# A change to a kernel

A Trainium2 kernel in raw Bass. Each change is traced through the code before it is run; then its result is given, and at the end why.

## The inputs

From the reference program:

~~~python
kernel_name = 'mk_adj_ffn_d1_adj_r2_e1c5f3'
_drawn_inputs = setup_inputs
def setup_inputs(seed: int=0):
    np.random.seed(seed)
    _w = jnp.asarray
    def _rec_inputs():
        import jax
        import jax.numpy as jnp
        _gk = jax.random.key(seed)
        x = -0.0002928 + 1 * jax.random.normal(jax.random.fold_in(_gk, 1), (4096, 256), jnp.float32)
        _w = (1.0 + jnp.arange(4096, dtype=jnp.float32)) ** (-0.5)
        _w = _w / _w.mean()
        _pij = jnp.clip(0.000976562 * _w[:, None] * _w[None, :], 0.0, 1.0)
        _a = jax.random.uniform(jax.random.fold_in(_gk, 2), (4096, 4096)) < _pij
        _a = jnp.logical_or(_a, jnp.eye(4096, dtype=bool))
        _af = _a.astype(jnp.float32)
        _af = _af * jax.random.uniform(jax.random.fold_in(_gk, 3), (4096, 4096), jnp.float32, 0.05, 1)
        adj = _af
        return (x, adj)
    x, adj = _rec_inputs()
    def _L0_gnn_setup():
        import jax, jax.numpy as jnp
        import numpy as np
        N = 4096
        IN_C = 256
        OUT_C = 256
        key = jax.random.key(seed)
        k1, k2, k3 = jax.random.split(key, 3)
        x = jax.random.normal(k1, (N, IN_C), dtype=jnp.float32)
        adj = jax.random.uniform(k2, (N, N), dtype=jnp.float32)
        w = jax.random.uniform(k3, (IN_C, OUT_C), dtype=jnp.float32)
        return {'x': x, 'adj': adj, 'w': w}
    _L0_gnn_all = _L0_gnn_setup()
    _L0_gnn_in = {k: v for k, v in _L0_gnn_all.items() if k in ('w',)}
    del _L0_gnn_all
    def _L0_ffn_setup():
        import jax, jax.numpy as jnp
        import numpy as np
        B, S, H, E, K = (8, 2048, 256, 8, 2)
        key = jax.random.key(seed)
        ks = jax.random.split(key, 7)
        s_h = 1.0 / np.sqrt(H)
        s_2h = 1.0 / np.sqrt(2 * H)
        return {'x': jax.random.normal(ks[0], (B, S, H), dtype=jnp.float32), 'gate_w': jax.random.uniform(ks[1], (H, E), minval=-s_h, maxval=s_h, dtype=jnp.float32), 'gate_b': jax.random.uniform(ks[2], (E,), minval=-s_h, maxval=s_h, dtype=jnp.float32), 'w1': jax.random.uniform(ks[3], (E, H, 2 * H), minval=-s_h, maxval=s_h, dtype=jnp.float32), 'b1': jax.random.uniform(ks[4], (E, 2 * H), minval=-s_h, maxval=s_h, dtype=jnp.float32), 'w2': jax.random.uniform(ks[5], (E, 2 * H, H), minval=-s_2h, maxval=s_2h, dtype=jnp.float32), 'b2': jax.random.uniform(ks[6], (E, H), minval=-s_2h, maxval=s_2h, dtype=jnp.float32)}
    _L0_ffn_all = _L0_ffn_setup()
    _L0_ffn_in = {k: v for k, v in _L0_ffn_all.items() if k in ('gate_w', 'gate_b', 'w1', 'b1', 'w2', 'b2')}
    del _L0_ffn_all
    return {'x': x, 'adj': adj, 'L0_gnn_w': _L0_gnn_in['w'], 'L0_ffn_gate_w': _L0_ffn_in['gate_w'], 'L0_ffn_gate_b': _L0_ffn_in['gate_b'], 'L0_ffn_w1': _L0_ffn_in['w1'], 'L0_ffn_b1': _L0_ffn_in['b1'], 'L0_ffn_w2': _L0_ffn_in['w2'], 'L0_ffn_b2': _L0_ffn_in['b2']}
def setup_inputs(seed=0):
    import zlib
    import numpy as np
    out = dict(_drawn_inputs(seed))
    spreads = {}
    factors = {'L0_ffn_gate_b': 3.717, 'L0_ffn_b1': 8.0, 'L0_ffn_b2': 7.128}
    for name, (base, spread) in spreads.items():
        noise = np.random.default_rng([zlib.crc32(name.encode()), seed]).standard_normal(out[name].shape)
        drawn = base * np.exp(spread * noise) if base else spread * noise
        out[name] = jnp.asarray(drawn.astype(out[name].dtype))
    for name, factor in factors.items():
        out[name] = (out[name] * factor).astype(out[name].dtype)
    return out
~~~

## The kernel

This version passes the check below. Parts that the changes do not touch are left out, as marked.

~~~python
from contextlib import ExitStack
import concourse.bass as bass
from concourse import mybir
F32 = mybir.dt.float32
F32R = mybir.dt.float32r
BF16 = mybir.dt.bfloat16
I32 = mybir.dt.int32
U32 = mybir.dt.uint32
ALU = mybir.AluOpType
ACT = mybir.ActivationFunctionType
AX = mybir.AxisListType
P = 128
N = 4096
C = 256
KC = C // P
NT = N // P
BW = 512
SUB = BW // P
NB = N // BW
NPAIR = NB // 2
PT = 2 * SUB
RING = 4
EARLY = 6
SUM_LAG = 3
YT = 2
NY = NT // YT
EPS = 1e-5
E = 8
F = 512
KF = F // P
SLOTS = 2 * NT + E - 1
PAD_ROW = 2 * N
FAR = 3.0e38
CW = 2 * NT
WIDTHS = dict(ident=P, before=P, lane=P, tile=SLOTS, expert=E, step=NT, column=CW, row=1)
DEG, BOTH, PROD = "deg", "both", "prod"
def plan():
# ... lines 38 to 40 left out
    for t in range(NPAIR):
        both = [(BOTH, jp, t, s) for jp in range(t) for s in range(4)]
        if t < 2:
            before = spread(both, left[:4]) + left[4:] if t else left
        else:
            before = spread(both[:-4], left) + both[-4:]
        ahead = deg[t + 1]
        now = (4, len(ahead) // 2, len(ahead), 0)[t]
        after = spread([(PROD, t, ip, s) for ip in range(t + 1) for s in range(4)], ahead[:now])
# ... lines 50 to 52 left out
def spread(pieces, others):
    out, k = [], 0
    for n, piece in enumerate(pieces):
        out.append(piece)
        while k < len(others) and (k + 1) * len(pieces) <= (n + 1) * len(others):
            out.append(others[k])
            k += 1
    return out
def const_slices():
    at, out = 0, {}
    for name, width in WIDTHS.items():
        out[name] = slice(at, at + width)
        at += width
    return out, at
class Chain:
    def __init__(self, eng, sem):
        self.eng, self.sem, self.n = eng, sem, 0
    def step(self, ins):
        self.n += 1
        ins.then_inc(self.sem, 1)
        self.eng.wait_ge(self.sem, self.n)
class Block:
    def __init__(self, n, kind, t, jp, ip, s, n_deg, n_both, n_prod):
        self.n, self.kind, self.t, self.jp, self.ip, self.s = n, kind, t, jp, ip, s
        self.j, self.strip, self.i = 2 * jp + s % 2, s // 2, 2 * ip + s // 2
        self.slot, self.load = n % RING, n // RING + 1
        self.multiplies = kind != DEG
        self.n_deg, self.n_both, self.n_prod = n_deg, n_both, n_prod
        self.halved = kind == DEG and ip == 0
# ... lines 82 to 96 left out
def graph_layer(nc, ctx, x, adj, adj_rows, w, gate_w, gate_b, const, rows, consts, at_const, acc, lg,
                weights):
    steps = blocks_of(plan())
    every = [b for step in steps for part in step for b in part]
    at = {b.n: b for b in every}
    last_t = NPAIR - 1
    def sb(name, shape, dt=F32):
        return ctx.enter_context(nc.sbuf_tensor(name, shape, dt))
    def ps(name, shape):
        return ctx.enter_context(nc.psum_tensor(name, shape, F32))
    def sem(name):
        return ctx.enter_context(nc.semaphore(name))
    w1r, w1l, w2l = weights.w1r, weights.w1l, weights.w2l
    zr = w1r.rearrange("p e k f -> p (e k f)").rearrange("p (t c) -> p t c", c=C)
    zl = w1l.rearrange("p e k f -> p (e k f)").rearrange("p (t c) -> p t c", c=C)
# ... lines 112 to 137 left out
    early = [raw[:, (tail_slot + 1 + n // 2) % RING, 2 * (n % 2):2 * (n % 2) + 2, :].rearrange("p a i -> p (a i)")
             for n in range(EARLY)]
    xh = [sum_v[:, k // 2, k % 2, :] for k in range(4)]
    xht = [sum_p[:, k // 2, k % 2, :] for k in range(4)]
# ... lines 142 to 200 left out
    BP = PT // YT
    adj_rows_v = adj_rows.rearrange("(b r p) (jp j) -> b jp p r j", r=2, p=P, jp=NPAIR)
    def rows_added(b):
        return [p.n_prod for p in every if p.kind == PROD and p.t == last_t][0] // 2 + b * YT // SUB + 1
    def n_both(t):
        return sum(b.kind == BOTH for b in every if b.t <= t)
    def n_sums(t):
        return max(b.n_deg + 1 for b in every if b.kind == DEG and b.ip == t)
    block = ctx.enter_context(nc.Block())
    @block.sync
    def _(sp):
        def load_x(t):
            sp.dma_start(acc[:, t * PT:(t + 1) * PT, :], x_pair[t]).then_inc(x_loaded[t], 16)
        def store_rows(pair):
            for q in range(BP):
                b = pair * BP + q
                sp.wait_ge(xh_ready, b + 1)
                sp.dma_start(rows_v[b], xh[q].rearrange("p (t c) -> p t c", t=YT)).then_inc(rows_stored[q], 16)
        load_x(0)
        sp.dma_start(w_raw[:, :, :], w.rearrange("(k p) c -> p k c", p=P)).then_inc(w_loaded, 16)
        sp.dma_start(consts[:, :], const).then_inc(const_loaded, 16)
        for b in every:
            if b.n >= RING:
                old = at[b.n - RING]
                if old.kind == DEG:
                    sp.wait_ge(summed_a, old.n_deg + 1)
                if old.kind == BOTH:
                    sp.wait_ge(summed_v, old.n_both + 1)
                    sp.wait_ge(summed_p, old.n_both + 1)
                if old.multiplies:
                    sp.wait_ge(a_low, old.n_prod + 1)
            if b.kind == DEG:
                sp.dma_start(raw[:, b.slot, :, :].rearrange("p (r a) j -> p r (a j)", r=2),
                             adj_rows_v[b.ip * SUB + b.s, b.jp]).then_inc(raw_loaded[b.slot], 16)
            else:
                sp.dma_start(raw[:, b.slot, :, :], adj[b.j, b.i]).then_inc(raw_loaded[b.slot], 16)
            if b.n in (0, 1, 2):
                load_x(b.n + 1)
            if b.n == RING:
                sp.dma_start(gw[:, :, :], gate_w.rearrange("(k p) e -> p k e", p=P)).then_inc(gate_loaded, 16)
                sp.dma_start(gb[:, 0, :], gate_b.partition_broadcast(P)).then_inc(gate_loaded, 16)
            if b.kind == PROD and b.t == last_t and b.ip >= 2 and b.s == 3:
                store_rows(b.ip - 2)
        sp.wait_ge(a_low, every[-4].n_prod + 1)
        sp.dma_start(x_end.rearrange("p a i -> p (a i)").rearrange("p (t c) -> p t c", c=C), x_pair[last_t]
                     ).then_inc(x_end_loaded, 16)
        store_rows(NPAIR - 2)
        sp.wait_ge(block_done, every[-1].n_prod + 1)
        for n in range(EARLY):
            weights.load(sp, n, early[n])
        store_rows(NPAIR - 1)
        for q in range(4):
            sp.wait_ge(rows_stored[q], 16 * NPAIR)
    @block.gpsimd
    def _(pool):
        pool.memset(ones[:, :], 1.0).then_inc(ones_set, 1)
        def halve(b):
            pool.wait_ge(raw_loaded[b.slot], 16 * b.load)
            halves = raw[:, b.slot, :, :].rearrange("p (r a) j -> p r a j", r=2)
            pool.tensor_tensor(halves[:, :, 0, :], halves[:, :, 0, :], halves[:, :, 1, :], ALU.add
                               ).then_inc(halved, 1)
        def sum_block(b):
            pool.wait_ge(raw_loaded[b.slot], 16 * b.load)
            out = sum_p[:, b.strip, :, :]
            src = raw[:, b.slot, 2:4, :]
            if b.n_both:
                pool.wait_ge(summed_p, b.n_both)
            if b.jp == 0 and b.s % 2 == 0:
                if b.ip > 1:
                    pool.wait_ge(folded, b.ip - 1)
                pool.tensor_copy(out, src).then_inc(summed_p, 1)
            else:
                pool.tensor_tensor(out, out, src, ALU.add).then_inc(summed_p, 1)
            if b.n_both + 1 == n_both(b.t):
                pool.wait_ge(summed_p, b.n_both + 1)
                pool.tensor_tensor(sum_p[:, :, 0, :], sum_p[:, :, 0, :], sum_p[:, :, 1, :], ALU.add
                                   ).then_inc(folded_p, 1)
        for b in every:
            if b.halved:
                halve(b)
            if b.kind == BOTH:
                sum_block(b)
        def load_x(b):
            if b >= 2:
                pool.wait_ge(relu_added, b - 1)
            pool.dma_start(xe[b % 2].rearrange("p (t c) -> p t c", t=YT), x_v[b]).then_inc(xe_loaded[b % 2], 16)
        pool.wait_ge(z_added, NPAIR)
        load_x(0)
        load_x(1)
        for b in range(NY - BP):
            pool.wait_ge(xe_loaded[b % 2], 16 * (b // 2 + 1))
            pool.wait_ge(e_ready, b + 1)
            for n in range(b * YT, (b + 1) * YT):
                last = pool.tensor_scalar(acc[:, n, :], acc[:, n, :], 0.0, dinv[:, n:n + 1], ALU.max, ALU.mult)
            last.then_inc(relu_made, 1)
            pool.wait_ge(relu_made, b + 1)
            a = acc[:, b * YT:(b + 1) * YT, :].rearrange(flat)
            pool.tensor_tensor(a, a, xe[b % 2], ALU.add).then_inc(relu_added, 1)
            if b + 2 < NY - BP:
                load_x(b + 2)
        for n in range(EARLY):
            weights.low_part(pool, n, early[n])
    @block.scalar
    def _(act):
        def xt_high_part(b):
            act.wait_ge(xt_made, b + 1)
            if b >= 2:
                act.wait_ge(y_made, b - 1)
            act.activation(xtr[:, b % 2, :], ps_x[:, b % 2, :], ACT.Copy).then_inc(xt_high, 1)
        def y_high_part(b):
            act.wait_ge(y_made, b + 1)
            act.activation(zr[:, b * YT:(b + 1) * YT, :].rearrange(flat), ps_y[:, b % 2, :],
                           ACT.Copy).then_inc(y_high, 1)
        def a_high_part(b):
            act.wait_ge(raw_loaded[b.slot], 16 * b.load)
            if b.n_prod >= 2:
                act.wait_ge(block_done, b.n_prod - 1)
            act.activation(ar[:, b.n_prod % 2, :, :], raw[:, b.slot, :, :], ACT.Copy).then_inc(a_high, 1)
        def sum_rows(b):
            if b.halved:
                act.wait_ge(halved, b.n_deg + 1)
            else:
                act.wait_ge(raw_loaded[b.slot], 16 * b.load)
            for k in range(2):
                tile = b.ip * PT + b.s * 2 + k
                half = raw[:, b.slot, 2 * k:2 * k + (1 if b.halved else 2), :]
                last = act.activation(half, half, ACT.Copy, accum_out=sum_a[:, tile, b.jp:b.jp + 1])
            last.then_inc(summed_a, 1)
        def degree_root(t):
            act.wait_ge(deg_inv, t + 1)
            act.activation(rs[:, 1, :], rs[:, 0, :], ACT.Sqrt).then_inc(deg_root, 1)
        def z_high_part(t):
            act.wait_ge(dinv_ready, t + 1)
            for i in range(PT):
                n = t * PT + i
                last = act.activation(zr[:, n, :], z[:, i, :], ACT.Copy, scale=dinv[:, n:n + 1])
                if i % SUB == SUB - 1:
                    last.then_inc(z_high, 1)
        def exps(b):
            act.wait_ge(acc_added, rows_added(b))
            e, used = (ee[b % 2], b - 1) if b < NY - BP else (ee_end[b % BP], NY - BP)
            if b >= 2:
                act.wait_ge(x2_ready, used)
            for i in range(YT):
                n = b * YT + i
                last = act.activation(e[:, i * C:(i + 1) * C], acc[:, n, :], ACT.Exp, scale=dinv[:, n:n + 1])
            last.then_inc(e_ready, 1)
        def row_root(pair, inv, root):
            act.wait_ge(inv, pair + 1)
            act.activation(rs[:, 1, :], rs[:, 0, :], ACT.Sqrt).then_inc(root, 1)
        def turned_rows(pair, batches):
            for q in batches:
                b = pair * BP + q
                act.wait_ge(xh_turned, b + 1)
                if pair:
                    act.wait_ge(logits_made, b - BP + 1)
                act.activation(xht[q], ps_x[:, q % 2, :], ACT.Copy).then_inc(xht_ready, 1)
        act.wait_ge(w_loaded, 16)
        act.activation(wr[:, :, :], w_raw[:, :, :], ACT.Copy).then_inc(w_high, 1)
        first = list(steps[0][0])
        row_root(0, var_inv, var_root)
        for b in range(1, NY + 2):
# ... lines 363 to 368 left out
            if b >= SUM_LAG and first:
                sum_rows(first.pop(0))
        while first:
            sum_rows(first.pop(0))
        for t, (before, after) in enumerate(steps):
            for b in before if t else ():
                if b.kind == DEG:
                    sum_rows(b)
                else:
                    a_high_part(b)
            degree_root(t)
            if t < 2:
                a_high_part(after[0])
            z_high_part(t)
            for b in after[1 if t < 2 else 0:]:
                if b.kind == DEG:
                    sum_rows(b)
# ... lines 386 to 391 left out
                if last_rows and pair and b.s >= 2:
                    turned_rows(pair - 1, (0, 1) if b.s == 2 else (2, 3))
                a_high_part(b)
                if last_rows and b.s == 0:
# ... lines 396 to 401 left out
        for q in range(BP):
            exps(last_t * BP + q)
        for n in range(EARLY):
            weights.high_part(act, n, early[n])
        row_root(last_t, var2_inv, var2_root)
        turned_rows(last_t, range(BP))
    @block.vector
    def _(dve):
        chain = Chain(dve, v_step)
        step = chain.step
        def newton(out, a, r, tmp, ready=None):
            step(dve.tensor_tensor(tmp, r, r, ALU.mult))
            step(dve.tensor_tensor(tmp, tmp, a, ALU.mult))
            step(dve.tensor_scalar(tmp, tmp, -0.5, 1.5, ALU.mult, ALU.add))
            last = dve.tensor_tensor(out, r, tmp, ALU.mult)
            if ready:
                last.then_inc(ready, 1)
            else:
                step(last)
        def statistics(t, tiles):
            for i in tiles:
                last = dve.bn_stats(stats[:, i, :], acc[:, t * PT + i, :])
            return last
        def variances(t, inv):
            for i in range(PT):
                last = dve.bn_aggr(mv[:, t * PT + i, :], stats[:, i, :])
            step(last)
            step(dve.tensor_scalar(rs[:, 2, :], mv[:, t * PT:(t + 1) * PT, 1], EPS, None, ALU.add))
            dve.reciprocal(rs[:, 0, :], rs[:, 2, :]).then_inc(inv, 1)
        def deviations(t, root):
            dve.wait_ge(root, t + 1)
            newton(rstd[:, t * PT:(t + 1) * PT], rs[:, 2, :], rs[:, 1, :], rs[:, 0, :], rstd_ready)
        def normalise(b):
            dve.wait_ge(rstd_ready, b // BP + 1)
            for i in range(b * YT, (b + 1) * YT):
                last = dve.tensor_scalar(acc[:, i, :], acc[:, i, :], mv[:, i, 0:1], rstd[:, i:i + 1],
                                         ALU.subtract, ALU.mult)
            last.then_inc(xn_ready, 1)
        def xt_low_part(b):
            dve.wait_ge(xt_high, b + 1)
            dve.tensor_tensor(xtl[:, b % 2, :], ps_x[:, b % 2, :], xtr[:, b % 2, :].bitcast(F32),
                              ALU.subtract).then_inc(xt_low, 1)
        def y_low_part(b):
            dve.wait_ge(y_high, b + 1)
            rows_ = slice(b * YT, (b + 1) * YT)
            dve.tensor_tensor(zl[:, rows_, :].rearrange(flat), ps_y[:, b % 2, :],
                              zr[:, rows_, :].rearrange(flat).bitcast(F32), ALU.subtract).then_inc(y_low, 1)
        def sum_block(b):
            dve.wait_ge(raw_loaded[b.slot], 16 * b.load)
            out = sum_v[:, b.strip, :, :]
            src = raw[:, b.slot, 0:2, :]
            if b.n_both:
                dve.wait_ge(summed_v, b.n_both)
            if b.jp == 0 and b.s % 2 == 0:
                if b.t > 1:
                    dve.wait_ge(deg_made, b.t - 1)
                dve.tensor_copy(out, src).then_inc(summed_v, 1)
            else:
                dve.tensor_tensor(out, out, src, ALU.add).then_inc(summed_v, 1)
        def fold(t):
            dve.wait_ge(summed_v, n_both(t))
            step(dve.tensor_tensor(sum_v[:, :, 0, :], sum_v[:, :, 0, :], sum_v[:, :, 1, :], ALU.add))
            dve.wait_ge(folded_p, t)
            dve.tensor_tensor(sum_v[:, :, 0, :], sum_v[:, :, 0, :], sum_p[:, :, 0, :], ALU.add).then_inc(folded, 1)
        pending = []
        strips = [0]
        def add_strip():
            b = pending.pop(0)
            dve.wait_ge(block_done, b.n_prod + 1)
            if strips[0]:
                dve.wait_ge(acc_added, strips[0])
            strips[0] += 1
            out = acc[:, b.i * SUB:(b.i + 1) * SUB, :]
            if b.kind == BOTH and b.jp == 0:
                dve.tensor_copy(out, ps_prod[:, b.strip, :, :]).then_inc(acc_added, 1)
            else:
                dve.tensor_tensor(out, ps_prod[:, b.strip, :, :], out, ALU.add).then_inc(acc_added, 1)
        def a_low_part(b):
            dve.wait_ge(a_high, b.n_prod + 1)
            k = b.n_prod % 2
            dve.tensor_tensor(al[:, k, :, :], raw[:, b.slot, :, :], ar[:, k, :, :].bitcast(F32),
                              ALU.subtract).then_inc(a_low, 1)
            if pending and pending[0].n_prod + 2 <= b.n_prod:
                add_strip()
            if b.s % 2 == 1:
                pending.append(b)
        def z_whole(t):
            pair = slice(t * PT, (t + 1) * PT)
            if t:
                dve.wait_ge(z_added, t)
            step(dve.tensor_tensor(z[:, :, :], zr[:, pair, :].bitcast(F32), zl[:, pair, :].bitcast(F32), ALU.add))
        def degrees(t):
            dve.wait_ge(summed_a, n_sums(t))
            step(dve.tensor_reduce(rs[:, 2, :], sum_a[:, t * PT:(t + 1) * PT, t:], AX.X, ALU.add))
            step(dve.tensor_scalar(rs[:, 2, :], rs[:, 2, :], 1.0, None, ALU.add))
            if t:
                dve.wait_ge(deg_made, t)
                step(dve.tensor_tensor(rs[:, 2, :], rs[:, 2, :], ps_x[:, 0, 0:PT], ALU.add))
            dve.reciprocal(rs[:, 0, :], rs[:, 2, :]).then_inc(deg_inv, 1)
            dve.wait_ge(deg_root, t + 1)
            newton(dinv[:, t * PT:(t + 1) * PT], rs[:, 2, :], rs[:, 1, :], rs[:, 0, :], dinv_ready)
        def z_low_part(t):
            for half in range(2):
                dve.wait_ge(z_high, 2 * t + half + 1)
                for i in range(half * SUB, (half + 1) * SUB):
                    n = t * PT + i
                    last = dve.scalar_tensor_tensor(zl[:, n, :], z[:, i, :], dinv[:, n:n + 1],
                                                    zr[:, n, :].bitcast(F32), ALU.mult, ALU.subtract)
                last.then_inc(z_low, 1)
        def add_z(t):
            if strips[0]:
                dve.wait_ge(acc_added, strips[0])
            for i in range(PT):
                n = t * PT + i
                if t:
                    last = dve.scalar_tensor_tensor(acc[:, n, :], z[:, i, :], dinv[:, n:n + 1], acc[:, n, :],
                                                    ALU.mult, ALU.add)
                else:
                    last = dve.tensor_scalar(acc[:, n, :], z[:, i, :], dinv[:, n:n + 1], None, ALU.mult)
            last.then_inc(z_added, 1)
            dve.wait_ge(z_added, t + 1)
        def x2(b):
            a = acc[:, b * YT:(b + 1) * YT, :].rearrange(flat)
            e = ee[b % 2]
            if b < NY - BP:
                dve.wait_ge(relu_added, b + 1)
            else:
                dve.wait_ge(relu_end, b - (NY - BP) + 1)
                e = ee_end[b % BP]
            dve.scalar_tensor_tensor(a, e, 1.0, a, ALU.min, ALU.add).then_inc(x2_ready, 1)
        def relu_x(b):
            a = acc[:, b * YT:(b + 1) * YT, :].rearrange(flat)
            dve.wait_ge(e_ready, b + 1)
            for n in range(b * YT, (b + 1) * YT):
                last = dve.tensor_scalar(acc[:, n, :], acc[:, n, :], 0.0, dinv[:, n:n + 1], ALU.max, ALU.mult)
            step(last)
            dve.tensor_tensor(a, a, x_end[:, b % BP, :], ALU.add).then_inc(relu_end, 1)
        def normalise_rows(pair):
            dve.wait_ge(rstd_ready, NPAIR + pair + 1)
            for q in range(BP):
                b = pair * BP + q
                if pair:
                    dve.wait_ge(rows_stored[q], 16 * pair)
                    dve.wait_ge(xh_turned, b - BP + 1)
                for i in range(YT):
                    n = b * YT + i
                    last = dve.tensor_scalar(xh[q][:, i * C:(i + 1) * C], acc[:, n, :], mv[:, n, 0:1],
                                             rstd[:, n:n + 1], ALU.subtract, ALU.mult)
                last.then_inc(xh_ready, 1)
        def variances2(pair):
            dve.wait_ge(x2_ready, (pair + 1) * BP)
            step(statistics(pair, range(PT)))
            variances(pair, var2_inv)
# ... lines 555 to 583 left out
        for t, (before, after) in enumerate(steps):
            z_whole(t)
            if t:
# ... lines 587 to 590 left out
                if before[-1].multiplies:
# ... lines 592 to 594 left out
                    for b in both[-2:]:
                        a_low_part(b)
                else:
                    for b in both[-2:]:
                        sum_block(b)
# ... lines 600 to 637 left out
    def _(pe):
        def transposes(b):
            pe.wait_ge(xn_ready, b + 1)
            if b >= 2:
                pe.wait_ge(xt_low, b - 1)
            for i in range(YT):
                for k in range(KC):
                    at_ = (i * KC + k) * P
                    last = pe.transpose(ps_x[:, b % 2, at_:at_ + P], acc[:, b * YT + i, k * P:(k + 1) * P], ident)
            last.then_inc(xt_made, 1)
# ... lines 648 to 679 left out
        def degrees(t):
            pe.wait_ge(folded, t)
            for i in range(PT):
                part = sum_v[:, i // SUB, 0, i % SUB * P:(i % SUB + 1) * P]
                last = pe.matmul(ps_x[:, 0, i:i + 1], part, ones[:, :], start=True, stop=True)
            last.then_inc(deg_made, 1)
        def turn_rows(first, batches):
            for q in batches:
                pe.wait_ge(xh_ready, first + (q + 1))
                if q >= 2:
                    pe.wait_ge(xht_ready, first + (q - 1))
                for m in range(YT * KC):
                    last = pe.transpose(ps_x[:, q % 2, m * P:(m + 1) * P], xh[q][:, m * P:(m + 1) * P], ident)
                last.then_inc(xh_turned, 1)
        def row_logits(first, batches):
            for q in batches:
                pe.wait_ge(xht_ready, first + (q + 1))
                for i in range(YT):
                    out = ps_y[:, 0, bass.ds((first + q) * (YT * E) + i * E, E)]
                    for k in range(KC):
                        m = i * KC + k
                        last = pe.matmul(out, xht[q][:, m * P:(m + 1) * P], gw[:, k, :],
                                         start=(k == 0), stop=(k == KC - 1), skip_group_check=True)
                last.then_inc(logits_made, 1)
        def logits_step(first, s):
            if s:
                row_logits(first, (2 * s - 2, 2 * s - 1))
            if s < 2:
                turn_rows(first, (2 * s, 2 * s + 1))
# ... lines 709 to 717 left out
        for t, (before, after) in enumerate(steps):
# ... lines 719 to 723 left out
            if t:
                base = lower[-4].n_prod
                inside = before[-1].multiplies
                product_group(base, base // 2 - 1, (t - 1) * PT,
                              lambda s: degrees(t) if s == 1 and inside else None)
                if not inside:
                    degrees(t)
            base = [b for b in after if b.multiplies][0].n_prod
            pe.wait_ge(z_low, 2 * t + 1)
            product_group(base, base // 2 - 1 if t else None, t * PT,
                          lambda s: pe.wait_ge(z_low, 2 * t + 2) if s == 0 else None)
            if 0 < t < last_t:
                with pe.Fori(0, t) as g:
# ... lines 737 to 746 left out
class Weights:
    COUNT = 2 * E
    def __init__(self, nc, ctx, w1, w2):
        self.nc, self.ctx, self.w1, self.w2 = nc, ctx, w1, w2
        self.w1r, self.w1l = self.tensor("w1r", KC, F), self.tensor("w1l", KC, F)
        self.w2r, self.w2l = None, self.tensor("w2l", KF, C)
        self.loaded = [ctx.enter_context(nc.semaphore(f"weights_loaded{n}")) for n in range(self.COUNT)]
        self.high_ready = ctx.enter_context(nc.semaphore("weights_high_ready"))
        self.low_ready = ctx.enter_context(nc.semaphore("weights_low_ready"))
    def tensor(self, name, chunks, width):
        return self.ctx.enter_context(self.nc.sbuf_tensor(name, [P, E, chunks, width], F32R))
    def parts(self, n):
        high, low = (self.w1r, self.w1l) if n < E else (self.w2r, self.w2l)
        return high[:, n % E].rearrange("p k f -> p (k f)"), low[:, n % E].rearrange("p k f -> p (k f)")
    def load(self, sp, n, buffer):
        src = self.w1[n] if n < E else self.w2[n - E]
        sp.dma_start(buffer.rearrange("p (k f) -> p k f", f=src.shape[1]), src.rearrange("(k p) f -> p k f", p=P)
                     ).then_inc(self.loaded[n], 16)
    def high_part(self, act, n, buffer):
        act.wait_ge(self.loaded[n], 16)
        act.activation(self.parts(n)[0], buffer, ACT.Copy).then_inc(self.high_ready, 1)
    def low_part(self, pool, n, buffer):
        high, low = self.parts(n)
        pool.wait_ge(self.high_ready, n + 1)
        pool.tensor_tensor(low, buffer, high.bitcast(F32), ALU.subtract).then_inc(self.low_ready, 1)
def route(nc, ctx, weights, b1, consts, at, lg, wts, ids, dst, tile_expert, b1a, b1_loaded):
    def sb(name, shape, dt=F32):
        return ctx.enter_context(nc.sbuf_tensor(name, shape, dt))
    def ps(name, shape):
        return ctx.enter_context(nc.psum_tensor(name, shape, F32))
    def sem(name):
        return ctx.enter_context(nc.semaphore(name))
    STAGES = 4
    stage = [b1a[:, 2 * k:2 * k + 2, :].rearrange("p e f -> p (e f)") for k in range(STAGES)]
    GROUP = 8
    ps_cnt = ps("ps_cnt", [P, NT, E])
    ps_tot = ps("ps_tot", [P, NT, E])
    ps_ids = ps("ps_ids", [P, 2, SLOTS])
    v_chain = sem("v_chain2")
    equal_ready = sem("equal_ready")
    row_ready = sem("row_ready")
    diff_ready = sem("diff_ready")
    exp_ready = sem("exp_ready")
    mask_ready = sem("mask_ready")
    counts_ready = sem("counts_ready")
    hot_ready = sem("hot_ready")
    hot_used = sem("hot_used")
    l2 = sb("l2", [P, NT, E])
    cand = sb("cand", [P, NT, E])
    hot1 = sb("hot1", [P, NT, E])
    hot2 = sb("hot2", [P, NT, E])
    mask = sb("mask", [P, NT, E])
    col = sb("col", [P, 8, NT])
    tot = sb("tot", [P, E, NT])
    keep = sb("keep", [P, E, NT])
    incl = sb("incl", [P, E, NT])
    ex = sb("ex", [P, 6, E])
    ti = sb("ti", [P, SLOTS, E])
    tf = sb("tf", [P, SLOTS])
    pos = sb("pos", [P, CW])
    pos_i = sb("pos_i", [P, 2, CW], I32)
    pos_f = sb("pos_f", [P, 2, CW])
    pos_b = sb("pos_b", [P, 2, CW], BF16)
    hot_r = sb("hot_r", [P, 2, GROUP, P], BF16)
    equal = sb("equal", [P, 2, GROUP, SLOTS], BF16)
    hot_q = sb("hot_q", [P, 2, GROUP, 2, SLOTS], BF16)
    ones = sb("ones2", [P, P])
    lane_b = sb("lane_b", [P, P], BF16)
    tile_b = sb("tile_b", [P, SLOTS], BF16)
    column_b = sb("column_b", [P, CW], BF16)
    v = incl[:, :, :].rearrange("p e t -> p (e t)")[:, 0:SLOTS]
    pad = tot[:, :, :].rearrange("p e t -> p (e t)")[:, 0:SLOTS]
    ones2_set = sem("ones2_set")
    def K(name):
        return consts[:, at[name]]
    block = ctx.enter_context(nc.Block())
    @block.gpsimd
    def _(pool):
        pool.memset(ones[:, :], 1.0).then_inc(ones2_set, 1)
        pool.memset(keep[:, :, :], 1.0).then_inc(ones2_set, 1)
        pool.wait_ge(ones2_set, 2)
        pool.memset(keep[:, :, 0:1], 0.0).then_inc(ones2_set, 1)
        for n in range(EARLY, Weights.COUNT):
            weights.low_part(pool, n, stage[n % STAGES])
    @block.sync
    def _(sp):
        for n in range(EARLY, Weights.COUNT):
            if n >= EARLY + STAGES:
                sp.wait_ge(weights.low_ready, n - STAGES + 1)
            weights.load(sp, n, stage[n % STAGES])
        sp.wait_ge(weights.low_ready, Weights.COUNT)
        sp.dma_start(b1a[:, :, :], b1.rearrange("e f -> (e f)").partition_broadcast(P)).then_inc(b1_loaded, 16)
    @block.scalar
    def _(act):
        act.wait_ge(diff_ready, 1)
        act.activation(col[:, 3, :], col[:, 2, :], ACT.Exp).then_inc(exp_ready, 1)
        matrices = list(range(EARLY, Weights.COUNT))
        for g in range(CW // GROUP):
            for n in matrices[:2 if g < 2 else 1]:
                weights.high_part(act, matrices.pop(0), stage[n % STAGES])
            act.wait_ge(equal_ready, g + 1)
            if g >= 2:
                act.wait_ge(hot_used, g - 1)
            act.activation(hot_q[:, g % 2, :, 1, :], equal[:, g % 2], ACT.Copy, scale=K("row")
                           ).then_inc(row_ready, 1)
        for n in matrices:
            weights.high_part(act, n, stage[n % STAGES])
    @block.vector
    def _(dve):
        ch = Chain(dve, v_chain)
        step = ch.step
        def over_e(ap):
            return ap.unsqueeze(2).broadcast_to([P, NT, E])
        def over_t(ap):
            return ap.unsqueeze(1).broadcast_to([P, NT, E])
        dve.tensor_copy(lane_b[:, :], K("lane"))
        dve.tensor_copy(column_b[:, :], K("column"))
        step(dve.tensor_copy(tile_b[:, :], K("tile")))
        idx = over_t(K("expert"))
        def pick(src, top, hot):
            step(dve.tensor_reduce(top, src, AX.X, ALU.max))
            step(dve.tensor_tensor(cand[:, :, :], src, over_e(top), ALU.is_equal))
            step(dve.scalar_tensor_tensor(cand[:, :, :], cand[:, :, :], -float(E), idx, ALU.mult, ALU.add))
            step(dve.tensor_reduce(col[:, 7, :], cand[:, :, :], AX.X, ALU.min))
            step(dve.tensor_tensor(hot, cand[:, :, :], over_e(col[:, 7, :]), ALU.is_equal))
        pick(lg[:, :, :], col[:, 0, :], hot1[:, :, :])
        step(dve.scalar_tensor_tensor(l2[:, :, :], hot1[:, :, :], -FAR, lg[:, :, :], ALU.mult, ALU.add))
        pick(l2[:, :, :], col[:, 1, :], hot2[:, :, :])
        dve.tensor_tensor(col[:, 2, :], col[:, 1, :], col[:, 0, :], ALU.subtract).then_inc(diff_ready, 1)
        dve.tensor_tensor(mask[:, :, :], hot1[:, :, :], hot2[:, :, :], ALU.add).then_inc(mask_ready, 1)
        dve.wait_ge(exp_ready, 1)
        step(dve.tensor_scalar(col[:, 4, :], col[:, 3, :], 1.0, None, ALU.add))
        step(dve.reciprocal(wts[:, 0, :], col[:, 4, :]))
        step(dve.tensor_tensor(wts[:, 1, :], wts[:, 0, :], col[:, 3, :], ALU.mult))
        dve.wait_ge(counts_ready, 1)
        dve.wait_ge(ones2_set, 3)
        step(dve.tensor_copy(tot[:, :, :], ps_tot[:, :, :].rearrange("p t e -> p e t")))
        step(dve.tensor_tensor_scan(incl[:, :, :].rearrange("p e t -> p (e t)"),
                                    keep[:, :, :].rearrange("p e t -> p (e t)"),
                                    tot[:, :, :].rearrange("p e t -> p (e t)"), 0.0, ALU.mult, ALU.add))
        rows_e = incl[:, :, NT - 1:NT].broadcast_to([P, E, NT])
        full = cand[:, :, :].rearrange("p t e -> p (t e)").rearrange("p (e t) -> p e t", e=E)
        step(dve.tensor_tensor(full, rows_e, K("step").unsqueeze(1).broadcast_to([P, E, NT]), ALU.is_gt))
        step(dve.tensor_reduce(ex[:, 0, :], full, AX.X, ALU.add))
        step(dve.tensor_tensor_scan(ex[:, 1, :], ones[:, 0:E], ex[:, 0, :], 0.0, ALU.mult, ALU.add))
        step(dve.tensor_tensor(ex[:, 2, :], ex[:, 1, :], ex[:, 0, :], ALU.subtract))
        step(dve.tensor_scalar(ex[:, 3, :], ex[:, 2, :], float(P), None, ALU.mult))
        step(dve.tensor_tensor(incl[:, :, :], incl[:, :, :], tot[:, :, :], ALU.subtract))
        step(dve.tensor_tensor(incl[:, :, :], incl[:, :, :], ex[:, 3, :].unsqueeze(2).broadcast_to([P, E, NT]),
                               ALU.add))
        step(dve.tensor_tensor(l2[:, :, :], ps_cnt[:, :, :], incl[:, :, :].rearrange("p e t -> p t e"), ALU.add))
        for k, hot in enumerate((hot1, hot2)):
            step(dve.tensor_tensor(cand[:, :, :], hot[:, :, :], l2[:, :, :], ALU.mult))
            step(dve.tensor_reduce(pos[:, k * NT:(k + 1) * NT], cand[:, :, :], AX.X, ALU.add))
        step(dve.tensor_copy(pos_i[:, 0, :], pos[:, :]))
        step(dve.tensor_scalar(pos_i[:, 1, :], pos_i[:, 0, :], P - 1, None, ALU.bitwise_and))
        step(dve.tensor_copy(pos_f[:, 1, :], pos_i[:, 1, :]))
        step(dve.tensor_tensor(pos_f[:, 0, :], pos[:, :], pos_f[:, 1, :], ALU.subtract))
        step(dve.tensor_scalar(pos_f[:, 0, :], pos_f[:, 0, :], 1.0 / P, None, ALU.mult))
        step(dve.tensor_copy(pos_b[:, :, :], pos_f[:, :, :]))
        def hots(g):
            k, columns = g % 2, slice(g * GROUP, (g + 1) * GROUP)
            def spread_over(ap, width):
                return ap[:, columns].unsqueeze(2).broadcast_to([P, GROUP, width])
            if g >= 2:
                dve.wait_ge(row_ready, g - 1)
                dve.wait_ge(hot_used, g - 1)
            dve.tensor_tensor(equal[:, k], tile_b[:, :].unsqueeze(1).broadcast_to([P, GROUP, SLOTS]),
                              spread_over(pos_b[:, 0, :], SLOTS), ALU.is_equal).then_inc(equal_ready, 1)
            dve.tensor_tensor(hot_r[:, k], lane_b[:, :].unsqueeze(1).broadcast_to([P, GROUP, P]),
                              spread_over(pos_b[:, 1, :], P), ALU.is_equal)
            dve.wait_ge(equal_ready, g + 1)
            dve.tensor_tensor(hot_q[:, k, :, 0, :], equal[:, k], spread_over(column_b, SLOTS), ALU.mult
                              ).then_inc(hot_ready, 1)
        for g in range(CW // GROUP):
            hots(g)
        step(dve.tensor_tensor(ti[:, :, :], ex[:, 1:2, :].broadcast_to([P, SLOTS, E]),
                               K("tile").unsqueeze(2).broadcast_to([P, SLOTS, E]), ALU.is_le))
        step(dve.tensor_reduce(tf[:, :], ti[:, :, :], AX.X, ALU.add))
        step(dve.tensor_scalar(tile_expert[:, :], tf[:, :], float(E - 1), None, ALU.min))
        dve.wait_ge(hot_used, CW // GROUP)
        step(dve.tensor_scalar(v[:, :], ps_ids[:, 0, :], float(P), -float(P), ALU.mult, ALU.add))
        step(dve.tensor_tensor(v[:, :], v[:, :], ps_ids[:, 1, :], ALU.add))
        step(dve.tensor_scalar(pad[:, :], v[:, :], 0.0, None, ALU.is_lt))
        step(dve.tensor_scalar(tf[:, :], K("row").broadcast_to([P, SLOTS]), float(PAD_ROW + P), None, ALU.add))
        step(dve.tensor_tensor(tf[:, :], tf[:, :], pad[:, :], ALU.mult))
        step(dve.tensor_tensor(dst[:, :], tf[:, :], v[:, :], ALU.add))
        step(dve.tensor_scalar(tf[:, :], v[:, :], float(N), -float(N), ALU.is_ge, ALU.mult))
        step(dve.tensor_scalar(v[:, :], v[:, :], 0.0, None, ALU.max))
        step(dve.tensor_tensor(ids[:, :], tf[:, :], v[:, :], ALU.add))
    @block.tensor
    def _(pe):
        pe.wait_ge(mask_ready, 1)
        pe.wait_ge(ones2_set, 1)
        flat = mask[:, :, :].rearrange("p t e -> p (t e)")
        pe.matmul(ps_cnt[:, :, :].rearrange("p t e -> p (t e)"), K("before"), flat, start=True, stop=True)
        pe.matmul(ps_tot[:, :, :].rearrange("p t e -> p (t e)"), ones[:, :], flat, start=True,
                  stop=True).then_inc(counts_ready, 1)
        for g in range(CW // GROUP):
            pe.wait_ge(hot_ready, g + 1)
            pe.wait_ge(row_ready, g + 1)
            for c in range(GROUP):
                last = pe.matmul(ps_ids[:, :, :].rearrange("p h q -> p (h q)"), hot_r[:, g % 2, c, :],
                                 hot_q[:, g % 2, c].rearrange("p h q -> p (h q)"), start=(g == 0 and c == 0),
                                 stop=(g == CW // GROUP - 1 and c == GROUP - 1), skip_group_check=True)
            last.then_inc(hot_used, 1)
class TileExperts:
    def __init__(self, eng, table, first, end):
        self.eng, self.table, self.first, self.end, self.known = eng, table, first, end, {}
    def around(self, n, q):
        self.n, self.q = n, q
        return self
    def of(self, step):
        n = self.n + step
        if n not in self.known:
            self.known[n] = self.eng.value_load(self.table[0:1, bass.ds(self.q + step, 1)], min_val=0,
                                                max_val=E - 1)
        return self.known[n]
    def ahead(self):
        if self.first <= self.n + 1 < self.end:
            self.of(1)
def experts(nc, ctx, b1a, b1_loaded, b2, rows, parts, consts, at, ids, dst, tile_expert, weights):
    def sb(name, shape, dt=F32):
        return ctx.enter_context(nc.sbuf_tensor(name, shape, dt))
    def ps(name, shape):
        return ctx.enter_context(nc.psum_tensor(name, shape, F32))
    def sem(name):
        return ctx.enter_context(nc.semaphore(name))
    UNROLL = 8
    RG = 4
    b2a = sb("b2a", [P, E, C])
    xg = sb("xg", [P, RG, C])
    xgr = sb("xgr", [P, C], F32R)
    xgl = sb("xgl", [P, C], F32R)
    h = sb("h", [P, F])
    hr = sb("hr", [P, 2, F], F32R)
    hl = sb("hl", [P, 2, F], F32R)
    yo = sb("yo", [P, 2, C])
    ps_h = ps("ps_h", [P, 2, F])
    ps_xt = ps("ps_xt", [P, 1, BW])
    ps_ht = ps("ps_ht", [P, 2, F])
    ps_o = ps("ps_o", [P, 2, BW])
    xg_loaded = [sem(f"xg_loaded{i}") for i in range(RG)]
    yo_stored = [sem(f"yo_stored{i}") for i in range(2)]
    b2_loaded = sem("b2_loaded")
    xg_turned = sem("xg_turned")
    xg_high = sem("xg_high")
    xg_low = sem("xg_low")
    h_made = sem("h_made")
    h_ready = sem("h_ready")
    h_turned = sem("h_turned")
    h_high = sem("h_high")
    h_low = sem("h_low")
    o_made = sem("o_made")
    o_ready = sem("o_ready")
    block = ctx.enter_context(nc.Block())
    def is_int(q):
        return isinstance(q, int)
    def stages(eng, stage):
        bodies = (SLOTS - 4) // UNROLL
        first = 3 + UNROLL * bodies
        known = TileExperts(eng, tile_expert, 0, 3)
        for q in range(-1, 3):
            stage(q, q % 4, known.around(q, q))
        with eng.Fori(0, bodies) as i:
            known = TileExperts(eng, tile_expert, 0, UNROLL)
            for n in range(UNROLL):
                stage(i * UNROLL + (n + 3), (n + 3) % 4, known.around(n, i * UNROLL + (n + 3)))
        known = TileExperts(eng, tile_expert, first, SLOTS)
        for q in range(first, SLOTS + 1):
            stage(q, q % 4, known.around(q, q))
    @block.sync
    def _(sp):
        sp.wait_ge(xg_loaded[0], 16)
        sp.dma_start(b2a[:, :, :], b2.rearrange("e f -> (e f)").partition_broadcast(P)).then_inc(b2_loaded, 16)
    @block.gpsimd
    def _(pool):
        def gather(q):
            if q >= RG:
                pool.wait_ge(xg_turned, q - RG + 1)
            pool.indirect_dma_start(xg[:, q % RG, :], None, rows,
                                    bass.IndirectOffsetOnAxis(ap=ids[:, q:q + 1].bitcast(U32), axis=0)
                                    ).then_inc(xg_loaded[q % RG], 16)
        def scatter(q):
            pool.wait_ge(o_ready, q + 1)
            if q >= 1:
                pool.wait_ge(yo_stored[1 - q % 2], 16 * ((q + 1) // 2))
            pool.indirect_dma_start(parts,
                                    bass.IndirectOffsetOnAxis(ap=dst[:, q:q + 1].bitcast(U32), axis=0),
                                    yo[:, q % 2, :], None).then_inc(yo_stored[q % 2], 16)
        for q in range(RG):
            gather(q)
        for q in range(SLOTS):
            scatter(q)
            if q + RG < SLOTS:
                gather(q + RG)
        pool.wait_ge(yo_stored[0], 16 * ((SLOTS + 1) // 2))
        pool.wait_ge(yo_stored[1], 16 * (SLOTS // 2))
    @block.scalar
    def _(act):
        def stage(q, k4, known):
            k = k4 % 2
            if not is_int(q) or q + 1 < SLOTS:
                act.wait_ge(xg_turned, q + 2)
                if not is_int(q) or q >= 0:
                    act.wait_ge(h_made, q + 1)
                act.activation(xgr[:, :], ps_xt[:, 0, 0:C], ACT.Copy).then_inc(xg_high, 1)
            if not is_int(q) or 0 <= q < SLOTS:
                act.wait_ge(h_turned, q + 1)
                if not is_int(q) or q >= 2:
                    act.wait_ge(o_made, q - 1)
                act.activation(hr[:, k, :], ps_ht[:, k, :], ACT.Relu).then_inc(h_high, 1)
        stages(act, stage)
    @block.vector
    def _(dve):
        def stage(q, k4, known):
            k = k4 % 2
            if not is_int(q) or 0 <= q < SLOTS:
                e = known.of(0)
                dve.wait_ge(h_made, q + 1)
                if is_int(q) and q == 0:
                    dve.wait_ge(b1_loaded, 16)
                if not is_int(q) or q >= 1:
                    dve.wait_ge(h_turned, q)
                dve.tensor_tensor(h[:, :], ps_h[:, k, :], b1a[:, bass.ds(e, 1), :].rearrange("p e f -> p (e f)"),
                                  ALU.add).then_inc(h_ready, 1)
            if not is_int(q) or q + 1 < SLOTS:
                dve.wait_ge(xg_high, q + 2)
                dve.tensor_tensor(xgl[:, :], ps_xt[:, 0, 0:C], xgr[:, :].bitcast(F32),
                                  ALU.subtract).then_inc(xg_low, 1)
            known.ahead()
            if not is_int(q) or q >= 1:
                e = known.of(-1)
                dve.wait_ge(o_made, q)
                if is_int(q) and q == 1:
                    dve.wait_ge(b2_loaded, 16)
                if not is_int(q) or q >= 3:
                    dve.wait_ge(yo_stored[1 - k], q * 8 - (8 if k else 16))
                dve.tensor_tensor(yo[:, 1 - k, :], ps_o[:, 1 - k, 0:C],
                                  b2a[:, bass.ds(e, 1), :].rearrange("p e f -> p (e f)"),
                                  ALU.add).then_inc(o_ready, 1)
            if not is_int(q) or 0 <= q < SLOTS:
                dve.wait_ge(h_high, q + 1)
                dve.scalar_tensor_tensor(hl[:, k, :], ps_ht[:, k, :], 0.0, hr[:, k, :].bitcast(F32),
                                         ALU.max, ALU.subtract).then_inc(h_low, 1)
        stages(dve, stage)
    @block.tensor
    def _(pe):
        ident = consts[:, at["ident"]]
        def stage(q, k4, known):
            k = k4 % 2
            if not is_int(q) or 0 <= q < SLOTS:
                e = known.of(0)
                pe.wait_ge(xg_low, q + 1)
                if not is_int(q) or q >= 2:
                    pe.wait_ge(h_ready, q - 1)
                for c in range(KC):
                    hi, lo = xgr[:, c * P:(c + 1) * P], xgl[:, c * P:(c + 1) * P]
                    mh, ml = (v[:, bass.ds(e, 1), c, :].rearrange("p e f -> p (e f)") for v in (weights.w1r, weights.w1l))
                    for n, (lhs, rhs) in enumerate(((hi, mh), (hi, ml), (lo, mh))):
                        last = pe.matmul(ps_h[:, k, :], lhs, rhs, start=(c == 0 and n == 0),
                                         stop=(c == KC - 1 and n == 2))
                last.then_inc(h_made, 1)
            known.ahead()
            if not is_int(q) or q + 1 < SLOTS:
                n = q + 1
                g = (k4 + 1) % RG
                pe.wait_ge(xg_loaded[g], n * 4 + (16 - 4 * g))
                if not is_int(q) or q >= 0:
                    pe.wait_ge(xg_low, n)
                for c in range(KC):
                    last = pe.transpose(ps_xt[:, 0, c * P:(c + 1) * P], xg[:, g, c * P:(c + 1) * P], ident)
                last.then_inc(xg_turned, 1)
            if not is_int(q) or q >= 1:
                e = known.of(-1)
                pe.wait_ge(h_low, q)
                if not is_int(q) or q >= 3:
                    pe.wait_ge(o_ready, q - 2)
                for c in range(KF):
                    hi, lo = hr[:, 1 - k, c * P:(c + 1) * P], hl[:, 1 - k, c * P:(c + 1) * P]
                    mh, ml = (v[:, bass.ds(e, 1), c, :].rearrange("p e f -> p (e f)") for v in (weights.w2r, weights.w2l))
                    for n, (lhs, rhs) in enumerate(((hi, mh), (hi, ml), (lo, mh))):
                        last = pe.matmul(ps_o[:, 1 - k, 0:C], lhs, rhs, start=(c == 0 and n == 0),
                                         stop=(c == KF - 1 and n == 2))
                last.then_inc(o_made, 1)
            if not is_int(q) or 0 <= q < SLOTS:
                pe.wait_ge(h_ready, q + 1)
                if not is_int(q) or q >= 2:
                    pe.wait_ge(h_low, q - 1)
                for c in range(KF):
                    last = pe.transpose(ps_ht[:, k, c * P:(c + 1) * P], h[:, c * P:(c + 1) * P], ident)
                last.then_inc(h_turned, 1)
        stages(pe, stage)
def combine(nc, ctx, parts, out, acc, wts):
    def sem(name):
        return ctx.enter_context(nc.semaphore(name))
    CT = 2
    NBATCH = NT // CT
    y = ctx.enter_context(nc.sbuf_tensor("y", [P, 2, NT, C], F32))
# ... lines 1146 to 1152 left out
    def batch(b):
        return slice(b * CT, (b + 1) * CT)
    def store(act, b):
        act.wait_ge(out_ready, b + 1)
        act.dma_start(out_v[b], acc[:, batch(b), :]).then_inc(out_stored, 16)
    block = ctx.enter_context(nc.Block())
    @block.sync
    def _(sp):
        for b in range(NBATCH):
            for k in range(2):
                sp.dma_start(y[:, k, batch(b), :], parts_v[k, b]).then_inc(y_loaded[b], 16)
    @block.scalar
    def _(act):
        for b in range(NBATCH):
            act.wait_ge(y_loaded[b], 32)
            for t in range(b * CT, (b + 1) * CT):
                last = act.activation(y[:, 1, t, :], y[:, 1, t, :], ACT.Copy, bias=-1.0, scale=wts[:, 1, t:t + 1])
            last.then_inc(second, 1)
            if b:
                store(act, b - 1)
        store(act, NBATCH - 1)
        act.wait_ge(out_stored, 16 * NBATCH)
    @block.vector
    def _(dve):
        for b in range(NBATCH):
            dve.wait_ge(y_loaded[b], 32)
            for t in range(b * CT, (b + 1) * CT):
                last = dve.scalar_tensor_tensor(acc[:, t, :], y[:, 0, t, :], wts[:, 0, t:t + 1], acc[:, t, :],
                                                ALU.mult, ALU.add)
            last.then_inc(first_added, 1)
            dve.wait_ge(first_added, b + 1)
            dve.wait_ge(second, b + 1)
            dve.tensor_tensor(acc[:, batch(b), :], acc[:, batch(b), :], y[:, 1, batch(b), :],
                              ALU.add).then_inc(out_ready, 1)
def graph_then_experts(nc, x, adj, adj_rows, w, gate_w, gate_b, w1, b1, w2, b2, const, out):
    at, width = const_slices()
    rows = nc.dram_tensor("rows", [N, C], F32, kind="Internal").ap()
    parts = nc.dram_tensor("parts", [2 * N + P, C], F32, kind="Internal").ap()
    with ExitStack() as whole:
        def sb(ctx, name, shape, dt=F32):
            return ctx.enter_context(nc.sbuf_tensor(name, shape, dt))
# ... lines 1194 to 1200 left out
        with ExitStack() as until_combine:
            weights = Weights(nc, until_combine, w1, w2)
            with ExitStack() as ctx:
                graph_layer(nc, ctx, x, adj, adj_rows, w, gate_w, gate_b, const, rows, consts, at, acc, lg,
                            weights)
            weights.w2r = weights.tensor("w2r", KF, C)
            b1a = sb(until_combine, "b1a", [P, E, F])
            b1_loaded = until_combine.enter_context(nc.semaphore("b1_loaded"))
            with ExitStack() as ctx:
                route(nc, ctx, weights, b1, consts, at, lg, wts, ids, dst, tile_expert, b1a, b1_loaded)
            with ExitStack() as ctx:
                experts(nc, ctx, b1a, b1_loaded, b2, rows, parts, consts, at, ids, dst, tile_expert, weights)
        with ExitStack() as ctx:
            combine(nc, ctx, parts, out, acc, wts)
def constants():
    import numpy as np
    lane = np.arange(P)
    table = dict(ident=np.eye(P), before=lane[:, None] < lane[None, :], lane=lane, tile=np.arange(SLOTS),
                 expert=np.arange(E), step=P * np.arange(NT), column=1 + np.arange(CW), row=lane[:, None])
    parts = [np.broadcast_to(table[name], (P, width)) for name, width in WIDTHS.items()]
    return np.ascontiguousarray(np.concatenate(parts, 1).astype(np.float32))
def kernel(**inputs):
# ... lines 1223 to 1234 left out
    args = [nc.dram_tensor(name, v.shape, mybir.dt.from_np(v.dtype), kind="ExternalInput").ap()
            for name, v in arrays.items()]
    args.append(nc.dram_tensor("out_0", (N, C), F32, kind="ExternalOutput").ap())
# ... lines 1238 to 1241 left out
~~~

## The check

Each version is built for the chip and then run in the instruction-level simulator with its race detector on. The run must end, and the outputs must be finite and agree with the reference within bounds. A version can fail by a data race, a semaphore race, a deadlock, NaN or inf, wrong values, a read of memory that it has not written, or a refusal by the build. The simulator fills memory that was never written with NaN and refuses most reads of bytes that still belong to an earlier tile.

## Change 1, to the kernel above

~~~diff
--- before.py
+++ after.py
@@ -838,11 +838,13 @@
         sp.dma_start(b1a[:, :, :], b1.rearrange("e f -> (e f)").partition_broadcast(P)).then_inc(b1_loaded, 16)
     @block.scalar
     def _(act):
+        matrices = list(range(EARLY, Weights.COUNT))
+        for n in matrices[:2]:
+            weights.high_part(act, matrices.pop(0), stage[n % STAGES])
         act.wait_ge(diff_ready, 1)
         act.activation(col[:, 3, :], col[:, 2, :], ACT.Exp).then_inc(exp_ready, 1)
-        matrices = list(range(EARLY, Weights.COUNT))
         for g in range(CW // GROUP):
-            for n in matrices[:2 if g < 2 else 1]:
+            for n in matrices[:2 if g == 0 else 1]:
                 weights.high_part(act, matrices.pop(0), stage[n % STAGES])
             act.wait_ge(equal_ready, g + 1)
             if g >= 2:
@@ -972,7 +974,7 @@
         return ctx.enter_context(nc.psum_tensor(name, shape, F32))
     def sem(name):
         return ctx.enter_context(nc.semaphore(name))
-    UNROLL = 8
+    UNROLL = 16
     RG = 4
     b2a = sb("b2a", [P, E, C])
     xg = sb("xg", [P, RG, C])
~~~

### Trace

1. The hunks in order.
 - `route`, scalar block: `matrices` is now built first, and two `high_part` calls move ahead of `act.wait_ge(diff_ready, 1)`. In the group loop the slice width becomes 2 for g == 0 only. Touched: `w1r`/`w2r`, `stage` (views of `b1a`), `loaded[n]`, `high_ready`.
 - `experts`: `UNROLL` goes from 8 to 16. Touched: the Fori trip count, `first`, the `k4` pattern, the register-held `q` in waits, and the cached `value_load` results on PE and DVE.

2. Which matrices are converted, and when? `EARLY` = 6 and `COUNT` = 16, so the list is 6..15. `matrices[:2]` is a copy, so popping is harmless: n = 6 pops 6, n = 7 pops 7. The group loop has CW // GROUP = 64 / 8 = 8 trips: g=0 takes 8, 9; g=1 takes 10; g=2 11; g=3 12; g=4 13; g=5 14; g=6 15; g=7 none. The trailing loop is empty. Before the change g=7 took 15. Ten calls in either version, in ascending order, so the meaning of `high_ready` ≥ n + 1 in `low_part` holds.

3. Can the early calls block the Exp for ever? They wait on `loaded[6]` and `loaded[7]` at 16. `sp` issues loads 6..9 with no wait, because `if n >= EARLY + STAGES` first holds at 10. No DVE or PE result is needed, so ACT reaches `diff_ready`. DVE waits for `exp_ready` only after it has issued `diff_ready` and `mask_ready`. No cycle there.

4. Can matrix 10, now at g=1, block? Its load waits `low_ready` ≥ 7, which is `low_part(6)`. That needs `high_ready` ≥ 7, met before the Exp. Matrix 11 at g=2 needs `low_part(7)`; matrix 15 at g=6 needs `low_part(11)`, whose high part was issued at g=2. Pool's loop waits only for its own `ones2_set` at 2 and for `high_ready`. Every prerequisite is an earlier ACT instruction, so all are met.

5. Are stage slots reused safely? Matrix 10 goes to `stage[2]`, held before by 6. `sp.wait_ge(weights.low_ready, n - STAGES + 1)` gives 7, so Pool has finished reading 6, and Pool itself waited for the high part of 6. ACT has then finished reading too. The `b1` load waits `low_ready` ≥ 16. Each matrix has its own `loaded[n]`, so no two DMAs share a count.

6. Do the earlier writes hit live data? Matrices 6 and 7 go to `w1r[:, 6]` and `w1r[:, 7]`, memory that `zr` aliased in `graph_layer`. The early calls begin the new Block, and the old readers (product matmuls) lie in the previous Block. Within that layer PE's final products are covered by `sp.wait_ge(block_done, every[-1].n_prod + 1)` ahead of the first weight loads, and `high_part` there already overwrites `w1r[:, 0]` to `[:, 5]`. `zr` is dead from that point. `stage` is written by SP at the top of this Block in both versions, and ACT reads it only behind `loaded[n]`. `w2r` for 8 and 9 is still written at g=0, after `diff_ready`.

7. Does ACT still meet `hot_q` ordering? The waits `equal_ready` g + 1 and `hot_used` g - 1 are unchanged. `col[:, 3, :]` is written by the Exp after `diff_ready`; the early copies touch no `col` bytes. Copy and Exp operands remain SBUF and legal.

8. Loop split in `stages`: SLOTS = 64 + 7 = 71. Before: bodies = 67 // 8 = 8, first = 67. Now: 67 // 16 = 4, first = 3 + 64 = 67. Prologue -1..2, loop 3..66, tail 67..71: no stage lost or doubled.

9. Does `k4` match q % 4? q = 16i + n + 3 and `k4` = (n + 3) % 4; 16 is a multiple of 4. At i=0, n=0: q=3, k4=3. PE turns n=4, g=0, and waits `xg_loaded[0]` ≥ 4·4 + 16 = 32, the second gather. Middle, i=2, n=5: q=40, k=0; DVE waits `yo_stored[1]` ≥ 320 - 16 = 304 = 19·16, the stores of 1..37. Last, i=3, n=15: q=66, k4=2, k=0; 528 - 16 = 512 = 32·16, stores 1..63, and output 65 reuses that slot. Right.

10. Are cached experts still per trip? At n=0 `of(-1)` loads table entry q - 1 afresh; `ahead` runs while n + 1 < 16; n=15 loads nothing ahead. The tail builds a new `TileExperts`. Values are right. The body holds 17 loads instead of 9 on PE and DVE. Whether register allocation bears that is not shown, and the Trainium skill does not state a register count; this is the remaining build risk. The larger body may cross an instruction cache block, which costs time only.

11. Weighing: counts, slots and loop bounds all close. The riskiest new access is the early write of `w1r[:, 6]`, closed by the `block_done` wait and the Block boundary, with its source closed by `loaded[6]`. Register pressure from 16 unrolled stages is only a possibility. The forecast is a pass.

Verdict before the run: it passes the check (chance of passing: 83 in 100).

### Result

The version passed the check.

## Why change 1 passed

A near version deadlocked:

~~~text
DeadlockException: Deadlock detected!
simulate(): machine quiescent with 6 timeline(s) still parked — deadlock:
  Core 0: PL waits for DVE, DVE waits for ACT, ACT waits for PE, PE waits for PL.
  The program has branches, so an instruction said to be still to come may never run.
  Core 0: PL is stuck at I-5960 (EventSemaphore, just before kernel.py:1034): o_ready (Sem206) is 24 and must be >= 25. DVE I-6746 (TensorTensor, kernel.py:1085) adds 1 on each pass of its loop, and DVE is stuck in that loop at I-6711; 24 more instructions would add to it.
[cut]
~~~

From that version to this one:

~~~diff
--- before.py
+++ after.py
@@ -839,9 +839,11 @@
     @block.scalar
     def _(act):
+        matrices = list(range(EARLY, Weights.COUNT))
+        for n in matrices[:2]:
+            weights.high_part(act, matrices.pop(0), stage[n % STAGES])
         act.wait_ge(diff_ready, 1)
         act.activation(col[:, 3, :], col[:, 2, :], ACT.Exp).then_inc(exp_ready, 1)
-        matrices = list(range(EARLY, Weights.COUNT))
         for g in range(CW // GROUP):
-            for n in matrices[:2 if g < 2 else 1]:
+            for n in matrices[:2 if g == 0 else 1]:
                 weights.high_part(act, matrices.pop(0), stage[n % STAGES])
             act.wait_ge(equal_ready, g + 1)
@@ -973,5 +975,5 @@
     def sem(name):
         return ctx.enter_context(nc.semaphore(name))
-    UNROLL = 22
+    UNROLL = 16
     RG = 4
     b2a = sb("b2a", [P, E, C])
~~~

The easiest place to break is the four-slot gather ring under a longer unroll. `stage` receives `(n + 3) % 4` in place of q % 4, and PE takes `g = (k4 + 1) % RG` and the wait `n * 4 + (16 - 4 * g)` from it. The two agree on every trip only if `UNROLL` is a multiple of 4. That rule comes from the code, and `UNROLL = 16` meets it.

The near version's 22 does not. Its second trip starts at q = 25 with k4 = 3, while 25 % 4 = 1. PE must turn gather 26 but takes g = 0 and waits for `xg_loaded[0]` to reach 26·4 + 16 = 120. Gathers 0, 4, ..., 24 bring it to 112, so gather 28 is needed. Pool issues that only after `scatter(24)`, which waits for `o_ready` at 25. That needs PE's second-layer product in stage 25, behind the blocked wait.

The message shows exactly `o_ready` at 24 and needing 25, with PE waiting for PL. The PE wait itself is not printed, so that link is derived. With 16, q = 3 waits for 32 on slot 0, which gather 4 supplies. The 64 loop stages, q = 3 to 66, split evenly: 4 bodies of 16, `first` = 67.

The trace in hindsight. Step 9 decided it: "16 is a multiple of 4" is the condition the near version breaks. Its sample values 32, 304 and 512 recount correctly. Step 11 ranked the early `w1r[:, 6]` write as riskiest, though step 9 had closed the more fragile place.

Step 6 is false in "`w2r` for 8 and 9 is still written at g=0": before the change g=0 took 6 and 7, and g=1 took 8 and 9. The write moved one group earlier, yet stays after `diff_ready`, so the conclusion stands.

Step 10's open doubt, 17 table loads per body on PE and DVE, is settled for the build and simulator by the pass; a chip was not run.

To carry over. When the unroll of a loop with a register-held index changes, check that it is a multiple of every ring length whose slot comes from the unrolled position, and evaluate slot and wait value at the first stage of the second trip.
